# xLSTM cell, layer norm, top-two routing and mixture-of-experts attention

A Trainium2 kernel in raw Bass, and a series of changes to it. Each change is traced through the code, then its result is given.

The kernel takes 16 sequences of 256 tokens through an xLSTM cell, a router that picks two of eight experts per token, and attention over 8 head pairs. Each compute engine runs its own instruction stream in slots 2 to 17; a prologue fills the pipeline, and then `attention(b, b + 1, b + 2)` overlaps attention for one sequence with routing for the next and the xLSTM cell for the one after. An attention unit n = 16b + u goes from scores in `ps_s` to exponentials in `prob`, is scaled on GpSimd, transposed into `ps_t`, copied to `probT` by ScalarE and multiplied with the values into `ps_v`. Every hand-over between engines, and every read on the vector engine of its own result, is ordered by counting semaphores. Some of these, such as `pT_ready`, start above zero to stand for buffers that are free at the beginning.

## The inputs

The reference program's inputs, by name, type and shape:

~~~text
L0_attn_x: float32 [16, 256, 128]
L0_attn_W: float32 [128, 512]
L0_attn_b: float32 [512]
L0_attn_input_bias: float32 [128]
L0_attn_scale: float32 [128]
L0_ffn_rW1: float32 [64, 128]
L0_ffn_rb1: float32 [64]
L0_ffn_ln_g: float32 [64]
L0_ffn_ln_b: float32 [64]
L0_ffn_rW2: float32 [8, 64]
L0_ffn_rb2: float32 [8]
L0_ffn_qW: float32 [8, 128, 128]
L0_ffn_qb: float32 [8, 128]
L0_ffn_kW: float32 [8, 128, 128]
L0_ffn_kb: float32 [8, 128]
L0_ffn_vW: float32 [8, 128, 128]
L0_ffn_vb: float32 [8, 128]
L0_ffn_oW: float32 [8, 128, 128]
L0_ffn_ob: float32 [8, 128]
~~~

## The kernel

This version passes the check below.

~~~python
import concourse.bass as bass
from concourse import mybir
from contextlib import ExitStack
fp32 = mybir.dt.float32
bf16 = mybir.dt.bfloat16
ALU = mybir.AluOpType
ACT = mybir.ActivationFunctionType
AX = mybir.AxisListType
B, T, D = 16, 256, 128
TILES = B * T // 128
GROUPS = TILES // 4
GT = 4 * 128
NE, H, DH = 8, 16, 8
R = D // 2
PAIRS = H // 2
UNITS = 2 * PAIRS
CAP = 10.0
SCALE = float(DH) ** -0.5
BELOW = -3.0e38
def xlstm_moe_attention(nc, x, W, b4, ib, scale, rW1, rb1, ln_g, ln_b, rW2, rb2,
                        qW, qb, kW, kb, vW, vb, oW, ob, out):
    ctx = ExitStack()
    with ctx:
        def sb(name, shape, dt=fp32):
            return ctx.enter_context(nc.sbuf_tensor(name, shape, dt))
        def ps(name, shape):
            return ctx.enter_context(nc.psum_tensor(name, shape, fp32))
        def sem(name):
            return ctx.enter_context(nc.semaphore(name))
        w_gates = sb("w_gates", [128, 4 * D])
        b_gates = sb("b_gates", [128, 4])
        b_in = sb("b_in", [128, 1])
        b_ti = sb("b_ti", [128, 1])
        b_no = sb("b_no", [128, 1])
        scale_bc = sb("scale_bc", [128, D])
        rw1 = sb("rw1", [128, R])
        rw2 = sb("rw2", [2 * R, 2 * NE])
        rb1_bc = sb("rb1_bc", [128, R])
        lng_bc = sb("lng_bc", [128, R])
        lnb_bc = sb("lnb_bc", [128, R])
        rb2_bc = sb("rb2_bc", [128, NE])
        q_w = sb("q_w", [128, H * NE * DH])
        k_w = sb("k_w", [128, H * NE * DH])
        v_w = sb("v_w", [128, H * NE * DH])
        o_w = sb("o_w", [128, PAIRS * D])
        q_b = sb("q_b", [128, PAIRS])
        k_b = sb("k_b", [128, PAIRS])
        v_b = sb("v_b", [128, H * NE * DH])
        ob_w = sb("ob_w", [NE, D])
        ident = sb("ident", [128, 128])
        eps5 = sb("eps5", [128, 1])
        eps8 = sb("eps8", [128, 1])
        rev = sb("rev", [128, NE])
        cap = sb("cap", [128, 1])
        mhalf = sb("mhalf", [128, 2])
        fence = sb("fence", [128, 1])
        xs = sb("xs", [128, TILES * D])
        gate = sb("gate", [128, 2 * TILES])
        mask = sb("mask", [128, B * 2 * T], bf16)
        st1 = sb("st1", [128, 12])
        mv1 = sb("mv1", [128, 4])
        ve1 = sb("ve1", [128, 2])
        rs1 = sb("rs1", [128, 2])
        x_n = sb("x_n", [128, T])
        x_nT = sb("x_nT", [128, T])
        g_r = sb("g_r", [128, T])
        g_a = sb("g_a", [128, T])
        g_i = sb("g_i", [128, T])
        g_o = sb("g_o", [128, T])
        g_z = sb("g_z", [128, T])
        run_m = sb("run_m", [128, T + 1])
        d_f = sb("d_f", [128, T])
        d_i = sb("d_i", [128, T])
        s_f = sb("s_f", [128, T])
        s_i = sb("s_i", [128, T])
        i_z = sb("i_z", [128, T])
        run_n = sb("run_n", [128, T])
        run_c = sb("run_c", [128, T])
        dn = sb("dn", [128, T])
        rdn = sb("rdn", [128, T])
        hid = sb("hid", [128, T])
        h_tok = sb("h_tok", [128, T])
        sq = sb("sq", [128, T])
        ssq = sb("ssq", [128, 2])
        ms = sb("ms", [128, 2])
        rms = sb("rms", [128, 2])
        st2 = sb("st2", [128, 12])
        mv2 = sb("mv2", [128, 4])
        ve2 = sb("ve2", [128, 2])
        rs2 = sb("rs2", [128, 2])
        x_n2 = sb("x_n2", [128, T])
        x_hT = sb("x_hT", [128, T])
        hr = sb("hr", [128, 2 * R])
        st3 = sb("st3", [128, 12])
        mv3 = sb("mv3", [128, 4])
        ve3 = sb("ve3", [128, 2])
        rs3 = sb("rs3", [128, 2])
        hr_n = sb("hr_n", [128, 2 * R])
        hr_g = sb("hr_g", [128, 2 * R])
        hr_b = sb("hr_b", [128, 2 * R])
        hr_T = sb("hr_T", [128, 128])
        lg = sb("lg", [128, 2 * NE])
        best = sb("best", [128, 4])
        eq = sb("eq", [128, 2 * NE])
        hit = sb("hit", [128, 2])
        oh = sb("oh", [128, 4 * NE])
        diff = sb("diff", [128, 2])
        ediff = sb("ediff", [128, 2])
        gsum = sb("gsum", [128, 2])
        g_e = sb("g_e", [128, 2 * 2 * NE])
        oh_w = sb("oh_w", [128, 4 * 128])
        g_w = sb("g_w", [128, 2 * 128])
        g_T = sb("g_T", [NE, T])
        x_cur = sb("x_cur", [128, T])
        q_m = [sb(f"q_m{i}", [128, 2 * T]) for i in range(2)]
        k_m = [sb(f"k_m{i}", [128, T]) for i in range(2)]
        v_m = [sb(f"v_m{i}", [128, 2 * 128]) for i in range(4)]
        prob = [sb(f"prob{i}", [128, 1024]) for i in range(4)]
        probT = [sb(f"probT{i}", [128, 1024]) for i in range(2)]
        negmax = sb("negmax", [128, 4 * 4])
        den = sb("den", [128, 4 * 4])
        fac = sb("fac", [128, 4 * 4])
        o_m = sb("o_m", [128, 2 * T])
        o_sum = sb("o_sum", [128, PAIRS * T])
        ps_s = [ps(f"ps_s{i}", [128, 1024]) for i in range(2)]
        ps_t = [ps(f"ps_t{i}", [128, 512]) for i in range(2)]
        ps_v = ps("ps_v", [128, 512])
        ps_m = ps("ps_m", [128, 512])
        names = """x_in w_in w_small zero ident_ready consts b_ready tail_zero
        stats1 mv1_ready ve1_ready rs1_ready xn_ready xn_ps xnT_ready fi_ps r_ready a_ready fi_ready oz_ps oz_ready
        i_ready ea_ready ln_ready f_ready m_ready df_sum df_ready di_ready sf_ready si_ready iz_ready n_ready c_ready
        ne_ready dn_ready rdn_ready h_ready
        h_ps ssq_ready htok_ready ms_ready rms_ready h3_ready x1_ready stats2 mv2_ready ve2_ready rs2_ready xn2_ready
        xn2_ps xhT_ready hr_ps hr_ready stats3 mv3_ready ve3_ready rs3_ready hrn_ready hrg_ready hrb_ready
        hrT_ps hrT_ready lg_ps lg_ready top diff_ready ediff_ready ohw_ready gw_ready mask_ps mask_ready gT_ps gT_ready
        ob_ps ob_ready
        xcur_ready qk_ps q_ready k_ready v_ps v_ready scores_ready negmax_ready probs_ready rden_ready fac_ready
        scaled_ready pT_ps pT_ready pv_ps om_ready osum_ready out_ps y_ready y_out""".split()
        s = {n: sem(n) for n in names}
        block = ctx.enter_context(nc.Block())
        def v3(ap, a):
            return ap.rearrange("p (a b) -> p a b", a=a)
        def seq(tab, g, per):
            return tab[:, bass.ds(g * per, per)]
        def bc(ap, n):
            return ap.rearrange("p (a o) -> p a o", o=1).to_broadcast([ap.shape[0], ap.shape[1], n])
        def tile2(ap):
            return ap.rearrange("p (a b) -> p a b", a=2)
        def over_tiles(ap):
            return ap.rearrange("p (o r) -> p o r", o=1).to_broadcast([128, 2, ap.shape[1]])
        def later(q):
            return not (isinstance(q, int) and q == 0)
        @block.sync
        def _(sp):
            xv = x.rearrange("b (h p) d -> p (b h) d", p=128)
            for c in range(4):
                sp.dma_start(xs[:, c * 1024:(c + 1) * 1024].rearrange("p (a d) -> p a d", a=8),
                             xv[:, c * 8:(c + 1) * 8, :]).then_inc(s["x_in"], 16)
            sp.dma_start(q_w[:, :], qW).then_inc(s["w_in"], 16)
            sp.dma_start(k_w[:, :], kW).then_inc(s["w_in"], 16)
            sp.dma_start(v_w[:, :], vW).then_inc(s["w_in"], 16)
            sp.dma_start(o_w[:, :], oW).then_inc(s["w_in"], 16)
            sp.dma_start(v_b[:, :], vb.to_broadcast([128, H * NE * DH])).then_inc(s["w_in"], 16)
            yv = out.rearrange("b (h p) d -> p (b h) d", p=128)
            with sp.Fori(0, B) as b:
                sp.wait_ge(s["y_ready"], b + 2)
                sp.dma_start(yv[:, bass.ds(2 * b, 2), :], tile2(seq(xs, b, 2 * D))).then_inc(s["y_out"], 16)
            sp.wait_ge(s["y_out"], 16 * B)
        @block.gpsimd
        def _(pool):
            pool.sem_inc(s["osum_ready"], 1)
            pool.memset(ident[:, :], 0.0).then_inc(s["zero"], 1)
            pool.wait_ge(s["zero"], 1)
            pool.affine_select(out=ident[:, :], in_=ident[:, :], compare_op=ALU.not_equal, fill=1.0, base=0,
                               pattern=[[-1, 128]], channel_multiplier=1).then_inc(s["ident_ready"], 1)
            pool.memset(mhalf[:, :], -0.5).then_inc(s["consts"], 1)
            pool.memset(cap[:, :], CAP).then_inc(s["consts"], 1)
            for e in range(NE):
                pool.memset(rev[:, e:e + 1], float(NE - e)).then_inc(s["consts"], 1)
            pool.memset(run_m[:, 0:1], 0.0).then_inc(s["consts"], 1)
            pool.memset(g_w[:, :], 0.0).then_inc(s["consts"], 1)
            pool.wait_ge(s["consts"], 12)
            def rsqrt(dst, src, given, done, q):
                pool.wait_ge(s[given], q + 1)
                pool.tensor_tensor(dst[:, :], src[:, :], mhalf[:, :], ALU.pow).then_inc(s[done], 1)
            def xlstm(sl, q):
                if sl == 2:
                    rsqrt(rs1, ve1, "ve1_ready", "rs1_ready", q)
                if sl == 6:
                    pool.wait_ge(s["fi_ready"], q + 1)
                    pool.tensor_tensor(g_i[:, :], g_i[:, :], cap[:, :].to_broadcast([128, T]), ALU.mult).then_inc(s["i_ready"], 1)
                if sl == 8:
                    pool.wait_ge(s["m_ready"], q + 1)
                    pool.tensor_tensor(d_f[:, :], g_r[:, :], run_m[:, 0:T], ALU.add).then_inc(s["df_sum"], 1)
                    pool.tensor_tensor(d_i[:, :], g_i[:, :], run_m[:, 1:T + 1], ALU.subtract).then_inc(s["di_ready"], 1)
                    pool.wait_ge(s["df_sum"], q + 1)
                    pool.tensor_tensor(d_f[:, :], d_f[:, :], run_m[:, 1:T + 1], ALU.subtract).then_inc(s["df_ready"], 1)
                if sl == 9:
                    pool.wait_ge(s["si_ready"], q + 1)
                    pool.tensor_tensor(i_z[:, :], s_i[:, :], g_z[:, :], ALU.mult).then_inc(s["iz_ready"], 1)
            def routing(sl, q):
                if sl == 2:
                    rsqrt(rms, ms, "ms_ready", "rms_ready", q)
                if sl == 3:
                    rsqrt(rs2, ve2, "ve2_ready", "rs2_ready", q)
                if sl == 8:
                    rsqrt(rs3, ve3, "ve3_ready", "rs3_ready", q)
                if sl == 9:
                    pool.wait_ge(s["hrn_ready"], 2 * q + 2)
                    pool.tensor_tensor(tile2(hr_g[:, :]), tile2(hr_n[:, :]), over_tiles(lng_bc[:, :]), ALU.mult).then_inc(s["hrg_ready"], 1)
                    pool.wait_ge(s["hrg_ready"], q + 1)
                    pool.tensor_tensor(tile2(hr_b[:, :]), tile2(hr_g[:, :]), over_tiles(lnb_bc[:, :]), ALU.add).then_inc(s["hrb_ready"], 1)
            def scaled(b, u):
                n = UNITS * b + u
                pool.wait_ge(s["fac_ready"], n + 1)
                for h in range(2):
                    p = tile2(prob[u % 4][:, h * 512:(h + 1) * 512])
                    pool.tensor_tensor(p, p, bc(fac[:, (u % 4) * 4 + 2 * h:(u % 4) * 4 + 2 * h + 2], T),
                                       ALU.mult).then_inc(s["scaled_ready"], 1)
            def summed(b, p):
                n = PAIRS * b + p
                pool.wait_ge(s["om_ready"], n + 2)
                if p == 0:
                    pool.wait_ge(s["out_ps"], b + 1)
                pool.tensor_tensor(o_sum[:, p * T:(p + 1) * T], o_m[:, 0:T], o_m[:, T:2 * T],
                                   ALU.add).then_inc(s["osum_ready"], 1)
            def attention(b, q2, q1):
                last = q2 is None
                for sl in range(2, UNITS + 2):
                    if sl > 2 and sl % 2 == 0:
                        summed(b, (sl - 4) // 2)
                    if sl - 1 < UNITS:
                        scaled(b, sl - 1)
                    elif not last:
                        scaled(b + 1, sl - 1 - UNITS)
                    if q2 is not None:
                        routing(sl, q2)
                    if q1 is not None:
                        xlstm(sl, q1)
                summed(b, PAIRS - 1)
            pool.wait_ge(s["w_small"], 16 * NSMALL)
            for sl in range(2, UNITS + 2):
                xlstm(sl, 0)
            for sl in range(2, UNITS + 2):
                routing(sl, 0)
                xlstm(sl, 1)
            scaled(0, 0)
            with pool.Fori(0, B - 2) as b:
                attention(b, b + 1, b + 2)
            attention(B - 2, B - 1, None)
            attention(B - 1, None, None)
        @block.scalar
        def _(act):
            act.sem_inc(s["pT_ready"], 2)
            act.wait_ge(s["tail_zero"], 1)
            small = [(w_gates[:, :], W), (b_gates[:, :], b4), (b_in[:, :], ib),
                     (scale_bc[:, :], scale.to_broadcast([128, D])), (rw1[:, :], rW1),
                     (rw2[0:R, 0:NE], rW2), (rw2[R:2 * R, NE:2 * NE], rW2),
                     (rb1_bc[:, :], rb1.to_broadcast([128, R])), (lng_bc[:, :], ln_g.to_broadcast([128, R])),
                     (lnb_bc[:, :], ln_b.to_broadcast([128, R])), (rb2_bc[:, :], rb2.to_broadcast([128, NE])),
                     (q_b[:, :], qb), (k_b[:, :], kb), (ob_w[:, :], ob)]
            assert len(small) == NSMALL
            for dst, src in small:
                act.dma_start(dst, src).then_inc(s["w_small"], 16)
            act.wait_ge(s["w_small"], 16 * NSMALL)
            act.activation(b_ti[:, :], b_in[:, :], ACT.Identity, bias=b_gates[:, 0:1]).then_inc(s["b_ready"], 1)
            act.wait_ge(s["b_ready"], 1)
            act.mul(b_ti[:, :], b_ti[:, :], 1.0 / CAP).then_inc(s["b_ready"], 1)
            act.mul(b_no[:, :], b_gates[:, 2:3], -1.0).then_inc(s["b_ready"], 1)
            act.mul(k_b[:, :], k_b[:, :], SCALE).then_inc(s["b_ready"], 1)
            act.wait_ge(s["b_ready"], 4)
            def xlstm(sl, q):
                if sl == 4:
                    act.wait_ge(s["xn_ps"], q + 1)
                    act.activation(x_nT[:, :], ps_m[:, 0:T], ACT.Copy).then_inc(s["xnT_ready"], 1)
                if sl == 5:
                    act.wait_ge(s["fi_ps"], q + 1)
                    act.activation(g_r[:, :], ps_m[:, 0:T], ACT.Relu, bias=b_gates[:, 1:2])
                    act.activation(g_a[:, :], ps_m[:, 0:T], ACT.Abs, bias=b_gates[:, 1:2]).then_inc(s["a_ready"], 1)
                    act.activation(g_i[:, :], ps_m[:, T:2 * T], ACT.Tanh, bias=b_ti[:, 0:1],
                                   scale=1.0 / CAP).then_inc(s["fi_ready"], 1)
                if sl == 6:
                    act.wait_ge(s["oz_ps"], q + 1)
                    act.activation(g_o[:, :], ps_m[:, 0:T], ACT.Exp, bias=b_no[:, 0:1], scale=-1.0)
                    act.activation(g_z[:, :], ps_m[:, T:2 * T], ACT.Tanh, bias=b_gates[:, 3:4]).then_inc(s["oz_ready"], 1)
                    act.wait_ge(s["a_ready"], q + 1)
                    act.activation(g_a[:, :], g_a[:, :], ACT.Exp, scale=-1.0).then_inc(s["ea_ready"], 1)
                if sl == 7:
                    act.wait_ge(s["ea_ready"], q + 1)
                    act.activation(g_a[:, :], g_a[:, :], ACT.Ln, bias=1.0).then_inc(s["ln_ready"], 1)
                if sl == 9:
                    act.wait_ge(s["di_ready"], q + 1)
                    act.activation(s_i[:, :], d_i[:, :], ACT.Exp).then_inc(s["si_ready"], 1)
                    act.wait_ge(s["df_ready"], q + 1)
                    act.activation(s_f[:, :], d_f[:, :], ACT.Exp).then_inc(s["sf_ready"], 1)
            def routing(sl, q):
                if sl == 2:
                    act.wait_ge(s["h_ps"], q + 1)
                    for j in range(2):
                        act.activation(sq[:, j * 128:(j + 1) * 128], ps_m[:, j * 128:(j + 1) * 128], ACT.Square,
                                       accum_out=ssq[:, j:j + 1]).then_inc(s["ssq_ready"], 1)
                    act.activation(h_tok[:, :], ps_m[:, 0:T], ACT.Copy).then_inc(s["htok_ready"], 1)
                if sl == 7:
                    act.wait_ge(s["xn2_ps"], q + 1)
                    act.activation(x_hT[:, :], ps_m[:, 0:T], ACT.Copy).then_inc(s["xhT_ready"], 1)
                if sl == 10:
                    act.wait_ge(s["hrT_ps"], q + 1)
                    act.activation(hr_T[:, :], ps_m[:, 0:128], ACT.Relu).then_inc(s["hrT_ready"], 1)
                if sl == 13:
                    act.wait_ge(s["diff_ready"], q + 1)
                    act.activation(ediff[:, :], diff[:, :], ACT.Exp).then_inc(s["ediff_ready"], 1)
                if sl == 15:
                    act.wait_ge(s["gT_ps"], q + 1)
                    act.activation(g_T[:, :], ps_m[0:NE, 0:T], ACT.Copy).then_inc(s["gT_ready"], 1)
                if sl == 14:
                    if later(q):
                        act.wait_ge(s["v_ps"], PAIRS * q)
                    act.activation(x_cur[:, :], x_hT[:, :], ACT.Copy).then_inc(s["xcur_ready"], 1)
            def exps(b, u):
                n = UNITS * b + u
                act.wait_ge(s["negmax_ready"], n + 1)
                for c in range(4):
                    act.activation(prob[u % 4][:, c * T:(c + 1) * T], ps_s[u % 2][:, c * T:(c + 1) * T], ACT.Exp,
                                   bias=negmax[:, (u % 4) * 4 + c:(u % 4) * 4 + c + 1],
                                   accum_out=den[:, (u % 4) * 4 + c:(u % 4) * 4 + c + 1]).then_inc(s["probs_ready"], 1)
            def to_sbuf(b, u):
                n = UNITS * b + u
                for h in range(2):
                    act.wait_ge(s["pT_ps"], 2 * n + 1 + h)
                    act.activation(probT[u % 2][:, h * 512:(h + 1) * 512], ps_t[h][:, :], ACT.Copy).then_inc(s["pT_ready"], 1)
            def attention(b, q2, q1):
                for sl in range(2, UNITS + 2):
                    if q2 is not None:
                        routing(sl, q2)
                    if q1 is not None:
                        xlstm(sl, q1)
                    to_sbuf(b, sl - 2)
                    if sl < UNITS:
                        exps(b, sl)
                    elif q2 is not None:
                        exps(b + 1, sl - UNITS)
            for sl in range(2, UNITS + 2):
                xlstm(sl, 0)
            for sl in range(2, UNITS + 2):
                routing(sl, 0)
                xlstm(sl, 1)
            exps(0, 0)
            exps(0, 1)
            with act.Fori(0, B - 2) as b:
                attention(b, b + 1, b + 2)
            attention(B - 2, B - 1, None)
            attention(B - 1, None, None)
        @block.vector
        def _(dve):
            dve.sem_inc(s["y_ready"], 1)
            dve.sem_inc(s["om_ready"], 1)
            dve.memset(rw2[:, :], 0.0).then_inc(s["tail_zero"], 1)
            def moments(st, mv, ve, src, width, n_stats, n_mv, n_ve, q):
                for j in range(2):
                    dve.bn_stats(st[:, 6 * j:6 * j + 6], src[j]).then_inc(s[n_stats], 1)
                dve.wait_ge(s[n_stats], 2 * q + 2)
                dve.memset(fence[:, :], 0.0)
                for j in range(2):
                    dve.bn_aggr(mv[:, 2 * j:2 * j + 2], st[:, 6 * j:6 * j + 6]).then_inc(s[n_mv], 1)
                dve.wait_ge(s[n_mv], 2 * q + 2)
                dve.tensor_scalar(ve[:, :], tile2(mv[:, :])[:, :, 1], 1e-5, None, ALU.add).then_inc(s[n_ve], 1)
            def x_tiles(q):
                return [xs[:, bass.ds(q * 2 * D + j * D, D)] for j in range(2)]
            def xlstm(sl, q):
                if sl == 2:
                    moments(st1, mv1, ve1, x_tiles(q), D, "stats1", "mv1_ready", "ve1_ready", q)
                if sl == 3:
                    dve.wait_ge(s["rs1_ready"], q + 1)
                    for j in range(2):
                        dve.tensor_scalar(x_n[:, j * D:(j + 1) * D], x_tiles(q)[j], mv1[:, 2 * j:2 * j + 1],
                                          rs1[:, j:j + 1], ALU.subtract, ALU.mult).then_inc(s["xn_ready"], 1)
                if sl == 8:
                    dve.wait_ge(s["ln_ready"], q + 1)
                    dve.scalar_tensor_tensor(g_r[:, :], g_r[:, :], -1.0, g_a[:, :], ALU.mult,
                                             ALU.subtract).then_inc(s["f_ready"], 1)
                    dve.wait_ge(s["i_ready"], q + 1)
                    dve.wait_ge(s["f_ready"], q + 1)
                    dve.tensor_tensor_scan(run_m[:, 1:T + 1], g_r[:, :], g_i[:, :], 0.0, ALU.add,
                                           ALU.max).then_inc(s["m_ready"], 1)
                if sl == 10:
                    dve.wait_ge(s["sf_ready"], q + 1)
                    dve.tensor_tensor_scan(run_n[:, :], s_f[:, :], s_i[:, :], 0.0, ALU.mult, ALU.add).then_inc(s["n_ready"], 1)
                    dve.wait_ge(s["iz_ready"], q + 1)
                    dve.tensor_tensor_scan(run_c[:, :], s_f[:, :], i_z[:, :], 0.0, ALU.mult, ALU.add).then_inc(s["c_ready"], 1)
                if sl == 11:
                    dve.wait_ge(s["n_ready"], q + 1)
                    dve.tensor_scalar(run_n[:, :], run_n[:, :], 1e-6, None, ALU.add).then_inc(s["ne_ready"], 1)
                    dve.wait_ge(s["ne_ready"], q + 1)
                    dve.scalar_tensor_tensor(dn[:, :], g_o[:, :], 1.0, run_n[:, :], ALU.add, ALU.mult).then_inc(s["dn_ready"], 1)
                if 12 <= sl < 16:
                    k = sl - 12
                    if k == 0:
                        dve.wait_ge(s["dn_ready"], q + 1)
                    dve.reciprocal(rdn[:, k * 64:(k + 1) * 64], dn[:, k * 64:(k + 1) * 64]).then_inc(s["rdn_ready"], 1)
                if sl == 16:
                    dve.wait_ge(s["c_ready"], q + 1)
                    dve.wait_ge(s["rdn_ready"], 4 * q + 4)
                    dve.tensor_tensor(hid[:, :], run_c[:, :], rdn[:, :], ALU.mult).then_inc(s["h_ready"], 1)
            steps = [0]
            def choose(rank, q):
                def step(ins):
                    steps[0] += 1
                    ins.then_inc(s["top"], 1)
                    dve.wait_ge(s["top"], TOP_STEPS * q + steps[0])
                lg3, eq3 = tile2(lg[:, :]), tile2(eq[:, :])
                o = tile2(oh[:, rank * 2 * NE:(rank + 1) * 2 * NE])
                steps[0] = 6 * rank
                top = best[:, 2 * rank:2 * rank + 2]
                step(dve.tensor_reduce(top, lg3, AX.X, ALU.max))
                step(dve.tensor_tensor(eq3, lg3, bc(top, NE), ALU.is_equal))
                step(dve.tensor_tensor(eq3, eq3, over_tiles(rev[:, :]), ALU.mult))
                step(dve.tensor_reduce(hit[:, :], eq3, AX.X, ALU.max))
                step(dve.tensor_tensor(o, eq3, bc(hit[:, :], NE), ALU.is_equal))
                if rank == 0:
                    step(dve.scalar_tensor_tensor(lg3, o, BELOW, lg3, ALU.mult, ALU.add))
            def gates(q):
                def step(ins):
                    steps[0] += 1
                    ins.then_inc(s["top"], 1)
                    dve.wait_ge(s["top"], TOP_STEPS * q + steps[0])
                steps[0] = 11
                g = [gate[:, bass.ds(r * TILES + 2 * q, 2)] for r in range(2)]
                dve.wait_ge(s["ediff_ready"], q + 1)
                step(dve.tensor_scalar(gsum[:, :], ediff[:, :], 1.0, None, ALU.add))
                step(dve.reciprocal(gsum[:, :], gsum[:, :]))
                dve.tensor_scalar(g[0], gsum[:, :], 1.0, None, ALU.mult)
                step(dve.tensor_tensor(g[1], ediff[:, :], gsum[:, :], ALU.mult))
                for r in range(2):
                    step(dve.tensor_tensor(tile2(g_e[:, r * 2 * NE:(r + 1) * 2 * NE]),
                                           tile2(oh[:, r * 2 * NE:(r + 1) * 2 * NE]), bc(g[r], NE), ALU.mult))
                assert steps[0] == TOP_STEPS
                dve.tensor_tensor(tile2(g_w[:, :])[:, :, 0:NE], tile2(g_e[:, 0:2 * NE]), tile2(g_e[:, 2 * NE:4 * NE]),
                                  ALU.add).then_inc(s["gw_ready"], 1)
            def routing(sl, q):
                if sl == 2:
                    dve.wait_ge(s["ssq_ready"], 2 * q + 2)
                    dve.tensor_scalar(ms[:, :], ssq[:, :], 1.0 / D, 1e-8, ALU.mult, ALU.add).then_inc(s["ms_ready"], 1)
                if sl == 3:
                    dve.wait_ge(s["htok_ready"], q + 1)
                    dve.wait_ge(s["rms_ready"], q + 1)
                    for j in range(2):
                        h_j = h_tok[:, j * D:(j + 1) * D]
                        dve.scalar_tensor_tensor(h_j, h_j, rms[:, j:j + 1], scale_bc[:, :], ALU.mult,
                                                 ALU.mult).then_inc(s["h3_ready"], 1)
                    dve.wait_ge(s["h3_ready"], 2 * q + 2)
                    dve.tensor_tensor(seq(xs, q, 2 * D), seq(xs, q, 2 * D), h_tok[:, :], ALU.add).then_inc(s["x1_ready"], 1)
                    dve.wait_ge(s["x1_ready"], q + 1)
                    moments(st2, mv2, ve2, x_tiles(q), D, "stats2", "mv2_ready", "ve2_ready", q)
                if sl == 4:
                    dve.wait_ge(s["rs2_ready"], q + 1)
                    for j in range(2):
                        dve.tensor_scalar(x_n2[:, j * D:(j + 1) * D], x_tiles(q)[j], mv2[:, 2 * j:2 * j + 1],
                                          rs2[:, j:j + 1], ALU.subtract, ALU.mult).then_inc(s["xn2_ready"], 1)
                if sl == 8:
                    dve.wait_ge(s["hr_ps"], q + 1)
                    dve.tensor_tensor(tile2(hr[:, :]), tile2(ps_m[:, 0:2 * R]), over_tiles(rb1_bc[:, :]),
                                      ALU.add).then_inc(s["hr_ready"], 1)
                    dve.wait_ge(s["hr_ready"], q + 1)
                    moments(st3, mv3, ve3, [hr[:, j * R:(j + 1) * R] for j in range(2)], R, "stats3", "mv3_ready", "ve3_ready", q)
                if sl == 9:
                    dve.wait_ge(s["rs3_ready"], q + 1)
                    for j in range(2):
                        dve.tensor_scalar(hr_n[:, j * R:(j + 1) * R], hr[:, j * R:(j + 1) * R], mv3[:, 2 * j:2 * j + 1],
                                          rs3[:, j:j + 1], ALU.subtract, ALU.mult).then_inc(s["hrn_ready"], 1)
                if sl == 11:
                    dve.wait_ge(s["lg_ps"], q + 1)
                    dve.tensor_tensor(tile2(lg[:, :]), tile2(ps_m[:, 0:2 * NE]), over_tiles(rb2_bc[:, :]),
                                      ALU.add).then_inc(s["lg_ready"], 1)
                    dve.wait_ge(s["lg_ready"], q + 1)
                    choose(0, q)
                if sl == 12:
                    choose(1, q)
                    dve.tensor_tensor(diff[:, :], best[:, 2:4], best[:, 0:2], ALU.subtract).then_inc(s["diff_ready"], 1)
                    for c in range(4):
                        src = oh[:, c * NE:(c + 1) * NE].rearrange("p (o e f) -> p o e f", o=1, f=1)
                        dst = oh_w[:, c * 128:(c + 1) * 128].rearrange("p (h e d) -> p h e d", h=2, e=NE)
                        dve.tensor_copy(dst, src.to_broadcast([128, 2, NE, DH])).then_inc(s["ohw_ready"], 1)
                if sl == 13:
                    dve.wait_ge(s["mask_ps"], q + 1)
                    dve.tensor_scalar(seq(mask, q, 2 * T), ps_m[:, :], 1.0, None, ALU.mult).then_inc(s["mask_ready"], 1)
                if sl == 14:
                    gates(q)
                if sl == 16:
                    dve.wait_ge(s["ob_ps"], q + 1)
                    dve.tensor_tensor(seq(xs, q, 2 * D), seq(xs, q, 2 * D), ps_m[:, 0:2 * D], ALU.add).then_inc(s["ob_ready"], 1)
            def qk_evac(b, p):
                n = PAIRS * b + p
                if p == 0:
                    dve.wait_ge(s["mask_ready"], b + 1)
                dve.wait_ge(s["qk_ps"], n + 1)
                qp = ps_m[:, 0:T].rearrange("p (o t) -> p o t", o=1).to_broadcast([128, 2, T])
                dve.scalar_tensor_tensor(tile2(q_m[p % 2][:, :]), qp, q_b[:, p:p + 1], tile2(seq(mask, b, 2 * T)),
                                         ALU.add, ALU.mult).then_inc(s["q_ready"], 1)
                dve.tensor_scalar(k_m[p % 2][:, :], ps_m[:, T:2 * T], SCALE, k_b[:, p:p + 1],
                                  ALU.mult, ALU.add).then_inc(s["k_ready"], 1)
            def v_evac(b, p):
                n = PAIRS * b + p
                dve.wait_ge(s["v_ps"], n + 1)
                dve.tensor_tensor(tile2(v_m[p % 4][:, :]), tile2(ps_m[:, 0:2 * 128]),
                                  over_tiles(v_b[:, p * 128:(p + 1) * 128]), ALU.add).then_inc(s["v_ready"], 1)
            def maxes(b, u):
                n = UNITS * b + u
                dve.wait_ge(s["scores_ready"], n + 1)
                dve.tensor_reduce(negmax[:, (u % 4) * 4:(u % 4) * 4 + 4],
                                  ps_s[u % 2][:, :].rearrange("p (c k) -> p c k", c=4), AX.X, ALU.max,
                                  negate=True).then_inc(s["negmax_ready"], 1)
            def factors(b, u):
                n = UNITS * b + u
                f = fac[:, (u % 4) * 4:(u % 4) * 4 + 4]
                dve.wait_ge(s["probs_ready"], 4 * n + 4)
                dve.reciprocal(f, den[:, (u % 4) * 4:(u % 4) * 4 + 4]).then_inc(s["rden_ready"], 1)
                dve.wait_ge(s["rden_ready"], n + 1)
                g2 = gate[:, bass.ds(u % 2 * TILES + 2 * b, 2)].rearrange("p (o t) -> p o t", o=1).to_broadcast([128, 2, 2])
                dve.tensor_tensor(tile2(f), tile2(f), g2, ALU.mult).then_inc(s["fac_ready"], 1)
            def masked(b, p):
                n = PAIRS * b + p
                dve.wait_ge(s["pv_ps"], 2 * n + 2)
                dve.wait_ge(s["osum_ready"], n + 1)
                dve.tensor_tensor(o_m[:, :], ps_v[:, :], seq(mask, b, 2 * T), ALU.mult).then_inc(s["om_ready"], 1)
            def attention(b, q2, q1):
                last = q2 is None
                for sl in range(2, UNITS + 2):
                    if sl - 1 < UNITS:
                        factors(b, sl - 1)
                    elif not last:
                        factors(b + 1, sl - 1 - UNITS)
                    if q2 is not None:
                        routing(sl, q2)
                    if sl < UNITS:
                        maxes(b, sl)
                    elif not last:
                        maxes(b + 1, sl - UNITS)
                    p = sl // 2 + 1
                    evac = qk_evac if sl % 2 == 0 else v_evac
                    if p < PAIRS:
                        evac(b, p)
                    elif not last:
                        evac(b + 1, p - PAIRS)
                    if sl % 2 == 1:
                        masked(b, (sl - 2) // 2)
                    if q1 is not None:
                        xlstm(sl, q1)
                dve.wait_ge(s["out_ps"], b + 2)
                dve.tensor_tensor(seq(xs, b, 2 * D), ps_m[:, 0:2 * D], seq(xs, b, 2 * D), ALU.add).then_inc(s["y_ready"], 1)
            dve.wait_ge(s["x_in"], 16 * 4)
            dve.wait_ge(s["w_small"], 16 * NSMALL)
            dve.wait_ge(s["consts"], 12)
            for sl in range(2, UNITS + 2):
                xlstm(sl, 0)
            for sl in range(2, UNITS + 2):
                routing(sl, 0)
                xlstm(sl, 1)
            dve.wait_ge(s["w_in"], 16 * 5)
            dve.wait_ge(s["b_ready"], 4)
            qk_evac(0, 0)
            v_evac(0, 0)
            maxes(0, 0)
            qk_evac(0, 1)
            factors(0, 0)
            maxes(0, 1)
            v_evac(0, 1)
            with dve.Fori(0, B - 2) as b:
                attention(b, b + 1, b + 2)
            attention(B - 2, B - 1, None)
            attention(B - 1, None, None)
        @block.tensor
        def _(pe):
            pe.sem_inc(s["out_ps"], 1)
            pe.wait_ge(s["ident_ready"], 1)
            pe.wait_ge(s["w_small"], 16 * NSMALL)
            def xlstm(sl, q, alone):
                if sl == 4:
                    pe.wait_ge(s["xn_ready"], 2 * q + 2)
                    if alone and q == 1:
                        pe.wait_ge(s["htok_ready"], 1)
                    for j in range(2):
                        last = pe.transpose(ps_m[:, j * 128:(j + 1) * 128], x_n[:, j * 128:(j + 1) * 128], ident[:, :])
                    last.then_inc(s["xn_ps"], 1)
                if sl == 5:
                    pe.wait_ge(s["xnT_ready"], q + 1)
                    pe.matmul(ps_m[:, 0:T], w_gates[:, D:2 * D], x_nT[:, :], start=True, stop=True)
                    pe.matmul(ps_m[:, T:2 * T], w_gates[:, 0:D], x_nT[:, :], start=True, stop=True).then_inc(s["fi_ps"], 1)
                if sl == 6:
                    pe.wait_ge(s["fi_ready"], q + 1)
                    pe.matmul(ps_m[:, 0:T], w_gates[:, 2 * D:3 * D], x_nT[:, :], start=True, stop=True)
                    pe.matmul(ps_m[:, T:2 * T], w_gates[:, 3 * D:4 * D], x_nT[:, :], start=True, stop=True).then_inc(s["oz_ps"], 1)
            def routing(sl, q, alone):
                if sl == 2:
                    pe.wait_ge(s["h_ready"], q + 1)
                    for j in range(2):
                        last = pe.transpose(ps_m[:, j * 128:(j + 1) * 128], hid[:, j * 128:(j + 1) * 128], ident[:, :])
                    last.then_inc(s["h_ps"], 1)
                if sl == 7:
                    pe.wait_ge(s["xn2_ready"], 2 * q + 2)
                    if alone:
                        pe.wait_ge(s["oz_ready"], 2)
                    for j in range(2):
                        last = pe.transpose(ps_m[:, j * 128:(j + 1) * 128], x_n2[:, j * 128:(j + 1) * 128], ident[:, :])
                    last.then_inc(s["xn2_ps"], 1)
                if sl == 8:
                    pe.wait_ge(s["xhT_ready"], q + 1)
                    for j in range(2):
                        last = pe.matmul(ps_m[:, j * R:(j + 1) * R], x_hT[:, j * 128:(j + 1) * 128], rw1[:, :], start=True, stop=True)
                    last.then_inc(s["hr_ps"], 1)
                if sl == 10:
                    pe.wait_ge(s["hrb_ready"], q + 1)
                    pe.transpose(ps_m[:, 0:128], hr_b[:, :], ident[:, :]).then_inc(s["hrT_ps"], 1)
                if sl == 11:
                    pe.wait_ge(s["hrT_ready"], q + 1)
                    pe.matmul(ps_m[:, 0:2 * NE], hr_T[:, :], rw2[:, :], start=True, stop=True).then_inc(s["lg_ps"], 1)
                if sl == 13:
                    pe.wait_ge(s["ohw_ready"], 4 * q + 4)
                    for c in range(4):
                        last = pe.transpose(ps_m[:, c * 128:(c + 1) * 128], oh_w[:, c * 128:(c + 1) * 128], ident[:, :])
                    last.then_inc(s["mask_ps"], 1)
                if sl == 15:
                    pe.wait_ge(s["gw_ready"], q + 1)
                    if alone:
                        pe.wait_ge(s["mask_ready"], 1)
                    for j in range(2):
                        last = pe.transpose(ps_m[:, j * 128:(j + 1) * 128], g_w[:, j * 128:(j + 1) * 128], ident[:, :])
                    last.then_inc(s["gT_ps"], 1)
                if sl == 16:
                    pe.wait_ge(s["gT_ready"], q + 1)
                    for j in range(2):
                        last = pe.matmul(ps_m[:, j * D:(j + 1) * D], g_T[:, j * 128:(j + 1) * 128], ob_w[:, :], start=True, stop=True)
                    last.then_inc(s["ob_ps"], 1)
            routing_read = {2: "htok_ready", 7: "xhT_ready", 8: "hr_ready", 10: "hrT_ready", 11: "lg_ready",
                            13: "mask_ready", 15: "gT_ready", 16: "ob_ready"}
            xlstm_read = {4: "xnT_ready", 5: "fi_ready", 6: "oz_ready"}
            def qk_proj(b, p):
                pe.matmul(ps_m[:, 0:T], q_w[:, p * 128:(p + 1) * 128], x_cur[:, :], start=True, stop=True)
                pe.matmul(ps_m[:, T:2 * T], k_w[:, p * 128:(p + 1) * 128], x_cur[:, :], start=True,
                          stop=True).then_inc(s["qk_ps"], 1)
            def v_proj(b, p):
                pe.wait_ge(s["k_ready"], PAIRS * b + p + 1)
                for c in range(2):
                    last = pe.matmul(ps_m[:, c * 128:(c + 1) * 128], x_cur[:, c * 128:(c + 1) * 128],
                                     v_w[:, p * 128:(p + 1) * 128], start=True, stop=True)
                last.then_inc(s["v_ps"], 1)
            def scores(b, u):
                n = UNITS * b + u
                p, r = u // 2, u % 2
                if r == 0:
                    pe.wait_ge(s["k_ready"], PAIRS * b + p + 1)
                if not (isinstance(b, int) and n < 2):
                    pe.wait_ge(s["probs_ready"], 4 * (n - 1))
                for j in range(2):
                    for h in range(2):
                        last = pe.matmul(ps_s[u % 2][:, h * 512 + j * T:h * 512 + (j + 1) * T],
                                         q_m[p % 2][64 * h:64 * h + 64, r * T + j * 128:r * T + (j + 1) * 128],
                                         k_m[p % 2][64 * h:64 * h + 64, :], start=True, stop=True)
                last.then_inc(s["scores_ready"], 1)
            def to_keys(b, u):
                n = UNITS * b + u
                for h in range(2):
                    pe.wait_ge(s["scaled_ready"], 2 * n + 1 + h)
                    pe.wait_ge(s["pT_ready"], 2 * n + 1 + h)
                    for j in range(2):
                        for c in range(2):
                            last = pe.transpose(ps_t[h][:, c * T + j * 128:c * T + (j + 1) * 128],
                                                prob[u % 4][:, h * 512 + j * T + c * 128:h * 512 + j * T + (c + 1) * 128],
                                                ident[:, :])
                    last.then_inc(s["pT_ps"], 1)
            def values(b, u):
                n = UNITS * b + u
                p, r = u // 2, u % 2
                pe.wait_ge(s["pT_ready"], 2 * n + 4)
                if r == 0:
                    pe.wait_ge(s["om_ready"], PAIRS * b + p + 1)
                for c in range(2):
                    for h in range(2):
                        last = pe.matmul(ps_v[64 * h:64 * h + 64, r * T:(r + 1) * T],
                                         v_m[p % 4][:, c * 128 + 64 * h:c * 128 + 64 * h + 64],
                                         probT[u % 2][:, h * 512 + c * T:h * 512 + (c + 1) * T],
                                         start=(c == 0), stop=(c == 1))
                last.then_inc(s["pv_ps"], 1)
            def project(b):
                for p in range(PAIRS):
                    if p == 0 or p == PAIRS - 1:
                        pe.wait_ge(s["osum_ready"], PAIRS * b + (PAIRS + 1 if p else PAIRS))
                    for half in range(2):
                        last = pe.matmul(ps_m[:, half * 128:(half + 1) * 128],
                                         o_sum[:, p * T + half * 128:p * T + (half + 1) * 128],
                                         o_w[:, p * D:(p + 1) * D], start=(p == 0 and half == 0),
                                         stop=(p == PAIRS - 1), skip_group_check=True)
                last.then_inc(s["out_ps"], 1)
            def attention(b, q2, q1):
                last = q2 is None
                for sl in range(2, UNITS + 2):
                    p = sl // 2 + 1
                    n = PAIRS * b + p
                    routes, runs = q2 is not None and sl in routing_read, q1 is not None and sl in xlstm_read
                    if sl == 2:
                        pe.wait_ge(s["y_ready"], b + 1)
                    elif routes or runs or (sl % 2 == 0 and (p <= PAIRS or not last)):
                        pe.wait_ge(s["v_ready" if sl % 2 == 0 else "k_ready"], n if sl % 2 == 0 else n + 1)
                    if routes:
                        routing(sl, q2, False)
                    if runs:
                        xlstm(sl, q1, False)
                    if sl < UNITS:
                        scores(b, sl)
                    elif not last:
                        scores(b + 1, sl - UNITS)
                    to_keys(b, sl - 2)
                    if routes:
                        pe.wait_ge(s[routing_read[sl]], q2 + 1)
                    if runs:
                        pe.wait_ge(s[xlstm_read[sl]], q1 + 1)
                    proj = qk_proj if sl % 2 == 0 else v_proj
                    if p < PAIRS:
                        proj(b, p)
                    elif not last:
                        if sl == UNITS - 2:
                            pe.wait_ge(s["xcur_ready"], q2 + 1)
                        proj(b + 1, p - PAIRS)
                    values(b, sl - 2)
                if not last:
                    pe.wait_ge(s["v_ready"], PAIRS * (b + 1) + 2)
                project(b)
            for sl in range(2, UNITS + 2):
                xlstm(sl, 0, True)
            for sl in range(2, UNITS + 2):
                if sl == 2:
                    pe.wait_ge(s["oz_ready"], 1)
                routing(sl, 0, True)
                xlstm(sl, 1, True)
            pe.wait_ge(s["w_in"], 16 * 5)
            pe.wait_ge(s["xcur_ready"], 1)
            pe.wait_ge(s["ob_ready"], 1)
            qk_proj(0, 0)
            v_proj(0, 0)
            scores(0, 0)
            pe.wait_ge(s["v_ready"], 1)
            qk_proj(0, 1)
            scores(0, 1)
            v_proj(0, 1)
            pe.wait_ge(s["v_ready"], 2)
            with pe.Fori(0, B - 2) as b:
                attention(b, b + 1, b + 2)
            attention(B - 2, B - 1, None)
            attention(B - 1, None, None)
NSMALL = 14
TOP_STEPS = 16
def kernel(**inputs):
    import numpy as np
    import concourse.bacc as bacc
    from concourse.bass_utils import run_bass_kernel_spmd
    a = {k.replace("L0_attn_", "a_").replace("L0_ffn_", "f_"): np.asarray(v) for k, v in inputs.items()}
    def by_head(w):
        return w.reshape(NE, H, DH, D).transpose(3, 1, 0, 2).reshape(D, H * NE * DH)
    def by_pair(v):
        return v.reshape(NE, PAIRS, 2, DH).transpose(2, 0, 3, 1).reshape(2 * NE * DH, PAIRS)
    arrays = {
        "x": a["a_x"], "W": a["a_W"], "b4": a["a_b"].reshape(4, D).T, "ib": a["a_input_bias"].reshape(D, 1),
        "scale": a["a_scale"].reshape(1, D), "rW1": a["f_rW1"].T, "rb1": a["f_rb1"].reshape(1, R),
        "ln_g": a["f_ln_g"].reshape(1, R), "ln_b": a["f_ln_b"].reshape(1, R), "rW2": a["f_rW2"].T,
        "rb2": a["f_rb2"].reshape(1, NE),
        "qW": by_head(a["f_qW"]), "qb": by_pair(a["f_qb"]), "kW": by_head(a["f_kW"]), "kb": by_pair(a["f_kb"]),
        "vW": by_head(a["f_vW"]), "vb": a["f_vb"].reshape(NE, H, DH).transpose(1, 0, 2).reshape(1, H * NE * DH),
        "oW": a["f_oW"].reshape(NE, D, PAIRS, 2, DH).transpose(3, 0, 4, 2, 1).reshape(2 * NE * DH, PAIRS * D),
        "ob": a["f_ob"],
    }
    arrays = {k: np.ascontiguousarray(v) for k, v in arrays.items()}
    nc = bacc.Bacc("TRN2", target_bir_lowering=False, num_devices=1)
    args = [nc.dram_tensor("in_" + k, v.shape, mybir.dt.from_np(v.dtype), kind="ExternalInput").ap()
            for k, v in arrays.items()]
    out = nc.dram_tensor("out_0", (B, T, D), fp32, kind="ExternalOutput").ap()
    xlstm_moe_attention(nc, *args, out)
    r = run_bass_kernel_spmd(nc, [{"in_" + k: v for k, v in arrays.items()}], core_ids=[0])
    return r.results[0]["out_0"]
~~~

## The check

Each version is built for the chip and then run in the instruction-level simulator with its race detector on. The run must end, and the outputs must be finite and agree with the reference within bounds. A version can fail by a data race (a PSUM bank conflict among them), a semaphore race, a deadlock, NaN or inf, wrong values, a read of memory that it has not written, or a refusal by the build. The simulator fills memory that was never written with NaN and refuses most reads of bytes that still belong to an earlier tile.

## Change 1, to the kernel above

~~~diff
--- before.py
+++ after.py
@@ -251,7 +251,7 @@
             attention(B - 1, None, None)
         @block.scalar
         def _(act):
-            act.sem_inc(s["pT_ready"], 2)
+            act.sem_inc(s["pT_ready"], 1)
             act.wait_ge(s["tail_zero"], 1)
             small = [(w_gates[:, :], W), (b_gates[:, :], b4), (b_in[:, :], ib),
                      (scale_bc[:, :], scale.to_broadcast([128, D])), (rw1[:, :], rW1),
@@ -398,7 +398,6 @@
                         dve.wait_ge(s["dn_ready"], q + 1)
                     dve.reciprocal(rdn[:, k * 64:(k + 1) * 64], dn[:, k * 64:(k + 1) * 64]).then_inc(s["rdn_ready"], 1)
                 if sl == 16:
-                    dve.wait_ge(s["c_ready"], q + 1)
                     dve.wait_ge(s["rdn_ready"], 4 * q + 4)
                     dve.tensor_tensor(hid[:, :], run_c[:, :], rdn[:, :], ALU.mult).then_inc(s["h_ready"], 1)
             steps = [0]
@@ -660,7 +659,7 @@
                 n = UNITS * b + u
                 for h in range(2):
                     pe.wait_ge(s["scaled_ready"], 2 * n + 1 + h)
-                    pe.wait_ge(s["pT_ready"], 2 * n + 1 + h)
+                    pe.wait_ge(s["pT_ready"], 2 * n + h)
                     for j in range(2):
                         for c in range(2):
                             last = pe.transpose(ps_t[h][:, c * T + j * 128:c * T + (j + 1) * 128],
@@ -670,7 +669,7 @@
             def values(b, u):
                 n = UNITS * b + u
                 p, r = u // 2, u % 2
-                pe.wait_ge(s["pT_ready"], 2 * n + 4)
+                pe.wait_ge(s["pT_ready"], 2 * n + 3)
                 if r == 0:
                     pe.wait_ge(s["om_ready"], PAIRS * b + p + 1)
                 for c in range(2):
~~~

The change starts pT_ready at 1 instead of 2, lowers the pT_ready waits in to_keys and values by one, and removes the c_ready wait before hid is computed. Two things are to be checked: whether every pT_ready threshold still stands for the same finished copies out of ps_t, and whether the run_c scan is known to have completed when the multiply into hid reads run_c.

`act.sem_inc(s["pT_ready"], 1)` sets the start value to 1, and `to_sbuf` adds one per copy, half 0 before half 1. Copy (n, h) therefore raises the semaphore to 2n + h + 2. Transposes of unit n into `ps_t[h]` must follow copy (n - 1, h), which leaves 2n + h, the number `to_keys` awaits. `values` needs both copies of unit n, and 1 + 2(n + 1) = 2n + 3. For n = 0 the thresholds 0 and 1 are met by the start value, when no copy is owed. Each threshold names the same copies.

The scan into `run_c` is issued in slot 10. Behind it on the vector queue come the addition to `run_n`, the multiply into `dn` and four reciprocals. The multiply into `hid` awaits `rdn_ready` at 4q + 4, raised by the last reciprocal. The Trainium skill, "VectorE: DVE Perf Modes", says a semaphore, or one intervening Vector instruction, removes a stale same-engine read. Here at least six instructions intervene in a strict FIFO queue and the last reciprocal is awaited, so `run_c` is complete.

Verdict: it passes the check.

Result: the version passed the check.

## Change 2, to the kernel above

~~~diff
--- before.py
+++ after.py
@@ -323,18 +323,18 @@
                     act.activation(prob[u % 4][:, c * T:(c + 1) * T], ps_s[u % 2][:, c * T:(c + 1) * T], ACT.Exp,
                                    bias=negmax[:, (u % 4) * 4 + c:(u % 4) * 4 + c + 1],
                                    accum_out=den[:, (u % 4) * 4 + c:(u % 4) * 4 + c + 1]).then_inc(s["probs_ready"], 1)
-            def to_sbuf(b, u):
+            def to_sbuf(b, u, h):
                 n = UNITS * b + u
-                for h in range(2):
-                    act.wait_ge(s["pT_ps"], 2 * n + 1 + h)
-                    act.activation(probT[u % 2][:, h * 512:(h + 1) * 512], ps_t[h][:, :], ACT.Copy).then_inc(s["pT_ready"], 1)
+                act.wait_ge(s["pT_ps"], 2 * n + 1 + h)
+                act.activation(probT[u % 2][:, h * 512:(h + 1) * 512], ps_t[h][:, :], ACT.Copy).then_inc(s["pT_ready"], 1)
             def attention(b, q2, q1):
                 for sl in range(2, UNITS + 2):
+                    to_sbuf(b, sl - 2, 0)
                     if q2 is not None:
                         routing(sl, q2)
                     if q1 is not None:
                         xlstm(sl, q1)
-                    to_sbuf(b, sl - 2)
+                    to_sbuf(b, sl - 2, 1)
                     if sl < UNITS:
                         exps(b, sl)
                     elif q2 is not None:
@@ -696,6 +696,7 @@
                     p = sl // 2 + 1
                     n = PAIRS * b + p
                     routes, runs = q2 is not None and sl in routing_read, q1 is not None and sl in xlstm_read
+                    to_keys(b, sl - 2)
                     if sl == 2:
                         pe.wait_ge(s["y_ready"], b + 1)
                     elif routes or runs or (sl % 2 == 0 and (p <= PAIRS or not last)):
@@ -708,7 +709,6 @@
                         scores(b, sl)
                     elif not last:
                         scores(b + 1, sl - UNITS)
-                    to_keys(b, sl - 2)
                     if routes:
                         pe.wait_ge(s[routing_read[sl]], q2 + 1)
                     if runs:
~~~

The change moves to_keys to the head of each attention slot on the tensor queue and splits to_sbuf so that half 0 is copied before routing and xlstm. Two things are to be checked: whether the scaled_ready and pT_ready counts awaited by the moved to_keys can be reached without later tensor work, and whether each half of ps_t and probT is free before it is overwritten.

Unit n, with u = sl - 2, has its `scores`, `maxes` and `exps` in slot sl - 2 and its `factors` and `scaled` in slot sl - 1. For units 0 and 1 the first three stand in slots 16 and 17 of the preceding sequence, and for unit 0 the last two in slot 17, or all of these in the prologue. Counted from 2, `pT_ready` at 2n + 1 + h asks for 2n - 1 + h copies, the last being copy (n - 1, h) of slot sl - 1. Neither count needs tensor work behind the head of slot sl. The half-0 copy waits only for the first transposes of that head, and half 1 of `to_keys` does not wait for that copy, so `routing` and `xlstm` between the two copies still get their tensor work.

The (2n - 1 + h)-th copy is the preceding reader of `ps_t[h]`, so the bank is free when `to_keys` writes it. `probT[u % 2]` was last read by `values` of unit n - 2, two slots earlier. Each new copy awaits `pT_ps` at 2n + 1 + h from a transpose issued after those matmuls, and matmuls complete in program order. Both halves are free.

Verdict: it passes the check.

Result: the version passed the check.

## Change 3, on top of change 2

~~~diff
--- before.py
+++ after.py
@@ -709,6 +709,7 @@
                         scores(b, sl)
                     elif not last:
                         scores(b + 1, sl - UNITS)
+                    to_keys(b, sl - 2)
                     if routes:
                         pe.wait_ge(s[routing_read[sl]], q2 + 1)
                     if runs:
~~~

The change adds a to_keys(b, sl - 2) call after scores while keeping the call at the head of the slot. Two things are to be checked: whether pT_ps rises by exactly the two counts per unit that to_sbuf assumes, and whether every transpose into ps_t[h] is ordered against the scalar engine's copy of that half into probT.

`to_keys` raises `pT_ps` once per half, so two calls in a slot add four counts per unit. `to_sbuf` awaits 2n + 1 + h, so in slot 3 the copies of unit 1 would be released at 3 and 4 by counts belonging to unit 0. That is one fault, but slot 2 of the first trip meets another before it.

There b = 0 and u = 0. The head call transposes unit 0 and raises `pT_ps` to 1, which releases the ScalarE copy of `ps_t[0]` into `probT[0]`. The tensor queue goes on to `scores(b, 2)`, which awaits `probs_ready` at 4: the four exponentials of unit 0. On ScalarE the four exponentials of unit 1 come next, and the copy is the fifth instruction after the awaited one.

The second `to_keys` then asks for `scaled_ready` at 1, already reached, and `pT_ready` at 1, below its start value of 2. Its transposes write `ps_t[0]` with nothing ordering them behind the copy's read. Both engines use one PSUM bank in all four quadrants, which on the chip is a collision and can corrupt the read.

Verdict: it fails with a data race.

Result: the version failed with a data race.

~~~text
PsumBankConflict: PSUM bank conflict (core 0): PE WRITE(ps_t0) and the earlier Activation READ(ps_t0) both use PSUM bank 4, partitions 0-31, and nothing orders them: the earlier instruction is Activation instruction #55 and engine PE is only synchronized with Activation instructions through #50. Two engines may not access one 2048-byte PSUM bank within the same 32-partition quadrant at the same time, reads included and whether or not their bytes overlap (here partitions 0-127 on Activation and 0-127 on PE): the bank is one single-ported RAM per partition and the hardware does not arbitrate. On trn2 the NEFF runs to completion and NRT reports TRAINIUM_NC_ERROR_TYPE_PSUM_COLLISION (NRT_EXEC_COMPLETED_WITH_ERR, code 1004), a colliding read can return corrupted data and a colliding Activation or DVE write is mostly dropped; measured for every pairing of a PE write, an Activation read or write and a DVE read or write in one block, clean across quadrants and across banks. Order the two with a semaphore wait, or put them on different banks. (neuron-cc's scheduler fences such pairs, in a pass concourse does not run; Tile serializes the accesses to each PSUM bank.)
[cut]
~~~

## Change 4, on top of change 1

~~~diff
--- before.py
+++ after.py
@@ -398,6 +398,7 @@
                         dve.wait_ge(s["dn_ready"], q + 1)
                     dve.reciprocal(rdn[:, k * 64:(k + 1) * 64], dn[:, k * 64:(k + 1) * 64]).then_inc(s["rdn_ready"], 1)
                 if sl == 16:
+                    dve.wait_ge(s["c_ready"], q + 1)
                     dve.wait_ge(s["rdn_ready"], 4 * q + 4)
                     dve.tensor_tensor(hid[:, :], run_c[:, :], rdn[:, :], ALU.mult).then_inc(s["h_ready"], 1)
             steps = [0]
@@ -659,7 +660,7 @@
                 n = UNITS * b + u
                 for h in range(2):
                     pe.wait_ge(s["scaled_ready"], 2 * n + 1 + h)
-                    pe.wait_ge(s["pT_ready"], 2 * n + h)
+                    pe.wait_ge(s["pT_ready"], 2 * n + 1 + h)
                     for j in range(2):
                         for c in range(2):
                             last = pe.transpose(ps_t[h][:, c * T + j * 128:c * T + (j + 1) * 128],
~~~

The change restores the c_ready wait before hid and raises the pT_ready wait in to_keys to 2 * n + 1 + h, with pT_ready still starting at 1. Two things are to be checked: whether to_sbuf can copy half 0 of a unit while to_keys waits to start half 1, and whether the 2 * n + 3 wait in values stands for both copies of its unit.

`pT_ready` starts at 1, and when half 0 of unit n is transposed the wait at 2n + 1 stands for 2n copies, all those of the units before. Half 1 awaits 2n + 2, which is 2n + 1 copies, so the copy of this unit's half 0 is now included. That copy needs `pT_ps` at 2n + 1, raised by the half-0 transposes already issued. Ahead of it in its ScalarE slot stand `routing` and `xlstm`; the tensor results they await in that slot come from the tensor `routing` and `xlstm`, which precede `to_keys`. Even the `v_ps` wait of slot 14 is met by `v_proj(b, 7)` in slot 13. The other engines' results they await, `di_ready` and `df_ready` in slot 9 and `diff_ready` in slot 13, come from the slot before. The copy can run, and half 1 follows. The reader of `ps_t[1]`, copy (n - 1, 1), is number 2n and is covered.

The two copies of unit n lift the count to 1 + 2n + 2 = 2n + 3, exactly the number in `values`, so `probT` is complete in both halves. The `c_ready` wait at q + 1 is met by the slot 10 scan into `run_c`, earlier on the same vector queue.

Verdict: it passes the check.

Result: the version passed the check.

## Change 5, on top of change 1

~~~diff
--- before.py
+++ after.py
@@ -388,7 +388,6 @@
                     dve.wait_ge(s["iz_ready"], q + 1)
                     dve.tensor_tensor_scan(run_c[:, :], s_f[:, :], i_z[:, :], 0.0, ALU.mult, ALU.add).then_inc(s["c_ready"], 1)
                 if sl == 11:
-                    dve.wait_ge(s["n_ready"], q + 1)
                     dve.tensor_scalar(run_n[:, :], run_n[:, :], 1e-6, None, ALU.add).then_inc(s["ne_ready"], 1)
                     dve.wait_ge(s["ne_ready"], q + 1)
                     dve.scalar_tensor_tensor(dn[:, :], g_o[:, :], 1.0, run_n[:, :], ALU.add, ALU.mult).then_inc(s["dn_ready"], 1)
@@ -398,6 +397,7 @@
                         dve.wait_ge(s["dn_ready"], q + 1)
                     dve.reciprocal(rdn[:, k * 64:(k + 1) * 64], dn[:, k * 64:(k + 1) * 64]).then_inc(s["rdn_ready"], 1)
                 if sl == 16:
+                    dve.wait_ge(s["c_ready"], q + 1)
                     dve.wait_ge(s["rdn_ready"], 4 * q + 4)
                     dve.tensor_tensor(hid[:, :], run_c[:, :], rdn[:, :], ALU.mult).then_inc(s["h_ready"], 1)
             steps = [0]
~~~

The change removes the n_ready wait before 1e-6 is added to run_n in place, and restores the c_ready wait before hid. Two things are to be checked: whether the scan writing run_n is known to have completed when the tensor_scalar reads it, in the prologue as well as in attention, and whether the c_ready wait covers the run_c scan that hid reads.

In slot 10 the vector queue issues the scan into `run_n`, which raises `n_ready`, and then the scan into `run_c`. In slot 11 the `tensor_scalar` reads and rewrites `run_n`. Inside `attention`, `factors` opens slot 11 and awaits `rden_ready` from a reciprocal queued behind both scans; in the second prologue loop `routing` does the same with `lg_ready`. The first prologue loop calls only `xlstm(sl, 0)`, so nothing lies between the two slots.

There the newest vector instruction known to be complete is the scan into `run_m`: `m_ready` released GpSimd, whose results released ScalarE, and `sf_ready` and `iz_ready` came back. The scan into `run_n` is the instruction after it, and no wait covers it. The read at q = 0 is a data race on `run_n`. The Trainium skill, "VectorE: DVE Perf Modes", records that one intervening Vector instruction removes the stale read; the `run_c` scan is one, so the check's rule is broken even where that measurement found no stale read.

`c_ready` at q + 1 covers the `run_c` scan, so `hid` is not at fault.

Verdict: it fails with a data race.

Result: the version failed with a data race.

~~~text
RaceCondition: Single-core race (core 0)
READ(run_n) without proper synchronization with prior op WRITE(run_n) which is DVE instruction #12, but this READ is only synchronized with DVE instructions through #11.
Prior Instruction I-1161 : DVE TensorScalarPtr wait:S[sf_ready]>=1 out=[dt.float32@run_n_set:[[256, 128], [1, 256]]] in=[dt.float32@s_f_set:[[256, 128], [1, 256]], 0, dt.float32@s_i_set:[[256, 128], [1, 256]]] op0=AluOpType.mult reverse0=False op1=AluOpType.add reverse1=False apply_transpose=False is_tensor_scalar_addr=False is_scalar_tensor_tensor=True is_tensor_tensor_scan=True negate_second_output=False  update:S[n_ready]++1
[cut]
~~~
